# Closing stage of the fused GNN and segmented-LSTM kernel: attention coefficients and ordering across prefix-sum blocks

A Trainium2 kernel in raw Bass, reviewed for correctness before it was run.

## The reference

~~~python
import numpy as np
import jax
import jax.numpy as jnp
def _softmax(x, axis=-1):
    return jax.nn.softmax(x, axis=axis)
def _gelu(x):
    return jax.nn.gelu(x, approximate=True)
def _silu(x):
    return jax.nn.silu(x)
def _sigmoid(x):
    return jax.nn.sigmoid(x)
def _layernorm(x, axis=-1, eps=1e-05):
    m = jnp.mean(x, axis=axis, keepdims=True)
    v = jnp.var(x, axis=axis, keepdims=True)
    return (x - m) / jnp.sqrt(v + eps)
def _scatter_add(tgt, idx, src, axis=0):
    return tgt.at[idx].add(src)
def _segment_sum(src, seg, n):
    return jax.ops.segment_sum(src, seg, n)
kernel_name = 'mk_adj_ffn_d1_adj_r2_f2d2fd'
def setup_inputs(seed: int=0):
    np.random.seed(seed)
    _w = jnp.asarray
    def _rec_inputs():
        import jax
        import jax.numpy as jnp
        _gk = jax.random.key(seed)
        x = -8.776e-05 + 1 * jax.random.normal(jax.random.fold_in(_gk, 1), (10000, 128), jnp.float32)
        _w = (1.0 + jnp.arange(10000, dtype=jnp.float32)) ** (-0.5)
        _w = _w / _w.mean()
        _pij = jnp.clip(0.0016 * _w[:, None] * _w[None, :], 0.0, 1.0)
        _a = jax.random.uniform(jax.random.fold_in(_gk, 2), (10000, 10000)) < _pij
        _a = jnp.logical_or(_a, jnp.eye(10000, dtype=bool))
        _af = _a.astype(jnp.float32)
        _af = _af * jax.random.uniform(jax.random.fold_in(_gk, 3), (10000, 10000), jnp.float32, 0.05, 1)
        adj = _af
        return (x, adj)
    x, adj = _rec_inputs()
    def _L0_gnn_setup():
        import jax, jax.numpy as jnp
        import numpy as np
        N_USER = 10000
        N_ITEM = 10000
        HID = 128
        key = jax.random.key(seed)
        k1, k2, k3, k4, k5, k6, k7 = jax.random.split(key, 7)
        scale = 1.0 / np.sqrt(HID)
        return {'user_feat': jax.random.normal(k1, (N_USER, HID), dtype=jnp.float32), 'item_feat': jax.random.normal(k2, (N_ITEM, HID), dtype=jnp.float32), 'adj': jax.random.uniform(k3, (N_USER, N_ITEM), dtype=jnp.float32), 'W_item': jax.random.uniform(k4, (HID, HID), dtype=jnp.float32, minval=-scale, maxval=scale), 'b_item': jax.random.uniform(k5, (HID,), dtype=jnp.float32, minval=-scale, maxval=scale), 'W_user': jax.random.uniform(k6, (HID, HID), dtype=jnp.float32, minval=-scale, maxval=scale), 'b_user': jax.random.uniform(k7, (HID,), dtype=jnp.float32, minval=-scale, maxval=scale)}
    _L0_gnn_all = _L0_gnn_setup()
    _L0_gnn_in = {k: v for k, v in _L0_gnn_all.items() if k in ('item_feat', 'W_item', 'b_item', 'W_user', 'b_user')}
    del _L0_gnn_all
    def _L0_ffn_setup():
        import jax, jax.numpy as jnp
        import numpy as np
        B, T, D, H, L = (16, 2048, 128, 128, 2)
        def _lstm(x, W_ih, W_hh, b_ih, b_hh):
            x_proj = jnp.einsum('btd,gd->btg', x, W_ih) + b_ih + b_hh
            h0 = jnp.zeros((x.shape[0], W_hh.shape[1]), x.dtype)
            c0 = jnp.zeros_like(h0)
            def step(carry, xp):
                h, c = carry
                gates = xp + h @ W_hh.T
                i, f, g, o = jnp.split(gates, 4, axis=-1)
                c = jax.nn.sigmoid(f) * c + jax.nn.sigmoid(i) * jnp.tanh(g)
                h = jax.nn.sigmoid(o) * jnp.tanh(c)
                return ((h, c), h)
            _, hs = jax.lax.scan(step, (h0, c0), jnp.swapaxes(x_proj, 0, 1))
            return jnp.swapaxes(hs, 0, 1)
        key = jax.random.key(seed)
        ks = jax.random.split(key, 9)
        s = 1.0 / np.sqrt(H)
        u = lambda k, shape: jax.random.uniform(k, shape, jnp.float32, -s, s)
        return {'x': jax.random.normal(ks[0], (B, T, D), jnp.float32), 'W_ih': u(ks[1], (4 * H, D)), 'W_hh': u(ks[2], (4 * H, H)), 'b_ih': u(ks[3], (4 * H,)), 'b_hh': u(ks[4], (4 * H,)), 'W_lin': u(ks[5], (L, H)), 'b_lin': u(ks[6], (L,)), 'fw_att': jnp.full((1, H), 0.001, jnp.float32), 'bw_att': jnp.full((1, H), 0.001, jnp.float32)}
    _L0_ffn_all = _L0_ffn_setup()
    _L0_ffn_in = {k: v for k, v in _L0_ffn_all.items() if k in ('W_ih', 'W_hh', 'b_ih', 'b_hh', 'W_lin', 'b_lin', 'fw_att', 'bw_att')}
    del _L0_ffn_all
    return {'x': x, 'adj': adj, 'L0_gnn_item_feat': _L0_gnn_in['item_feat'], 'L0_gnn_W_item': _L0_gnn_in['W_item'], 'L0_gnn_b_item': _L0_gnn_in['b_item'], 'L0_gnn_W_user': _L0_gnn_in['W_user'], 'L0_gnn_b_user': _L0_gnn_in['b_user'], 'L0_ffn_W_ih': _L0_ffn_in['W_ih'], 'L0_ffn_W_hh': _L0_ffn_in['W_hh'], 'L0_ffn_b_ih': _L0_ffn_in['b_ih'], 'L0_ffn_b_hh': _L0_ffn_in['b_hh'], 'L0_ffn_W_lin': _L0_ffn_in['W_lin'], 'L0_ffn_b_lin': _L0_ffn_in['b_lin'], 'L0_ffn_fw_att': _L0_ffn_in['fw_att'], 'L0_ffn_bw_att': _L0_ffn_in['bw_att']}
def reference(x, adj, L0_gnn_item_feat, L0_gnn_W_item, L0_gnn_b_item, L0_gnn_W_user, L0_gnn_b_user, L0_ffn_W_ih, L0_ffn_W_hh, L0_ffn_b_ih, L0_ffn_b_hh, L0_ffn_W_lin, L0_ffn_b_lin, L0_ffn_fw_att, L0_ffn_bw_att):
    import jax
    import jax.numpy as jnp
    def _L0_gnn_ref(user_feat, item_feat, adj, W_item, b_item, W_user, b_user):
        import jax, jax.numpy as jnp
        import numpy as np
        N_USER = 10000
        N_ITEM = 10000
        HID = 128
        h = item_feat @ W_item.T + b_item
        b = user_feat @ W_user.T + b_user
        return jax.nn.relu(adj @ h + b)
    def _L0_ffn_ref(x, W_ih, W_hh, b_ih, b_hh, W_lin, b_lin, fw_att, bw_att):
        import jax, jax.numpy as jnp
        import numpy as np
        B, T, D, H, L = (16, 2048, 128, 128, 2)
        def _lstm(x, W_ih, W_hh, b_ih, b_hh):
            x_proj = jnp.einsum('btd,gd->btg', x, W_ih) + b_ih + b_hh
            h0 = jnp.zeros((x.shape[0], W_hh.shape[1]), x.dtype)
            c0 = jnp.zeros_like(h0)
            def step(carry, xp):
                h, c = carry
                gates = xp + h @ W_hh.T
                i, f, g, o = jnp.split(gates, 4, axis=-1)
                c = jax.nn.sigmoid(f) * c + jax.nn.sigmoid(i) * jnp.tanh(g)
                h = jax.nn.sigmoid(o) * jnp.tanh(c)
                return ((h, c), h)
            _, hs = jax.lax.scan(step, (h0, c0), jnp.swapaxes(x_proj, 0, 1))
            return jnp.swapaxes(hs, 0, 1)
        lstm_out = _lstm(x, W_ih, W_hh, b_ih, b_hh)
        logits = jnp.einsum('bth,lh->btl', lstm_out, W_lin) + b_lin
        g = jax.lax.stop_gradient(jnp.argmax(logits, axis=-1).astype(lstm_out.dtype))[..., None]
        w = g * lstm_out
        inc = jnp.cumsum(w, axis=1)
        prefix = inc - w
        suffix = inc[:, -1:, :] - inc
        return 2.0 * lstm_out + prefix * fw_att + suffix * bw_att
    x = x + _L0_gnn_ref(_layernorm(x, axis=-1), L0_gnn_item_feat, adj, L0_gnn_W_item, L0_gnn_b_item, L0_gnn_W_user, L0_gnn_b_user)
    x = x + _L0_ffn_ref(_layernorm(x, axis=-1)[None], L0_ffn_W_ih, L0_ffn_W_hh, L0_ffn_b_ih, L0_ffn_b_hh, L0_ffn_W_lin, L0_ffn_b_lin, L0_ffn_fw_att, L0_ffn_bw_att)[0]
    return x
_drawn_inputs = setup_inputs
def setup_inputs(seed=0):
    import zlib
    import numpy as np
    out = dict(_drawn_inputs(seed))
    spreads = {'L0_ffn_fw_att': (0.0010000000474974513, 0.6),
     'L0_ffn_bw_att': (0.0010000000474974513, 0.6)}
    factors = {}
    for name, (base, spread) in spreads.items():
        noise = np.random.default_rng([zlib.crc32(name.encode()), seed]).standard_normal(out[name].shape)
        drawn = base * np.exp(spread * noise) if base else spread * noise
        out[name] = jnp.asarray(drawn.astype(out[name].dtype))
    for name, factor in factors.items():
        out[name] = (out[name] * factor).astype(out[name].dtype)
    return out
~~~

## The kernel before

This version failed with a data race:

~~~text
RaceCondition: Single-core race (core 0)
WRITE(w_g) without proper synchronization with prior op READ(w_g) which is DVE instruction #1612, but this WRITE is only synchronized with DVE instructions through #1611.
Prior Instruction I-6016 : DVE TensorScalarPtr wait:S[fin_done]>=4 out=[dt.float32@x1_set:[[10000, 128], [1, 500]]] in=[dt.float32@w_g_set:[[500, 128], [1, 500]], dt.float32@mfw_set:[[1, 128], [1, 1]], dt.float32@x1_set:[[10000, 128], [1, 500]]] op0=AluOpType.mult reverse0=False op1=AluOpType.add reverse1=False apply_transpose=False is_tensor_scalar_addr=False is_scalar_tensor_tensor=True is_tensor_tensor_scan=False negate_second_output=False  update:S[fin_done]++1
Current Instruction I-6018 : DVE TensorScalarPtr wait:S[d_ready]>=2 out=[dt.float32@w_g_set:[[500, 128], [1, 500]]] in=[dt.float32@psD_set:[[512, 128], [1, 500]], dt.float32@thr_set:[[1, 128], [1, 1]], dt.float32@uh_set+556:[[10154, 128], [1, 500]]] op0=AluOpType.is_gt reverse0=False op1=AluOpType.mult reverse1=False apply_transpose=False is_tensor_scalar_addr=False is_scalar_tensor_tensor=True is_tensor_tensor_scan=False negate_second_output=False  update:S[fin_done]++1
~~~

~~~python
from contextlib import ExitStack
import concourse.bass as bass
from concourse import mybir
P = 128
N = 10000
HID = 128
NB = 20
BW = N // NB
CH = N // P
TAIL = N - CH * P
PIECES = 12
SLOTS = 4
SIZES = [CH // PIECES + (r < CH % PIECES) for r in range(PIECES)]
STARTS = [sum(SIZES[:r]) for r in range(PIECES)]
MAXC = max(SIZES)
SUB = 4
SW = BW // SUB
EPS = 1e-5
HANDOVER_TOL = 2.0 ** -19
GB = [0, 11, 17, NB]
K = [55, 100, 60]
W = [56, 50, 48]
T = [(GB[g + 1] - GB[g]) * BW for g in range(3)]
L = [T[g] // K[g] for g in range(3)]
STEPS = [W[g] + L[g] for g in range(3)]
OFF = [sum(W[:g + 1]) for g in range(3)]
FIRST_STEP = [sum(STEPS[:g]) for g in range(3)]
UHW = N + sum(W)
AT = dict(relu=1, x1=3, centre2=6, copy2=8, square2=9, var2=12, eps2=13, rstd2=14, diag2=18,
          bcast2=22, norm2=24, plus2=25, centre1=30, copy1=32, square1=33, var1=36, eps1=37,
          rstd1=38, diag1=42, bcast1=46, norm1=48)
STORE_AT = 10
A_BLOCKS = (12, 18)
A_SLOTS = [3 * i + 2 for i in range(26)]
B_SLOTS = [-1] + [2 * i + 1 for i in range(39)]
assert STEPS[0] == 6 * len(A_SLOTS) and STEPS[1] == 2 * len(B_SLOTS)
def group_of(block):
    return max(g for g in range(3) if GB[g] <= block)
def program(nc, xT, itemT, adj_main, adj_tail, w_itemT, b_item, w_userT, b_user, w_ihT, w_hhT,
            b_ih, b_hh, w_linT, b_lin, fw, bw, out):
    f32 = mybir.dt.float32
    i32 = mybir.dt.int32
    ALU = mybir.AluOpType
    ACT = mybir.ActivationFunctionType
    ds = bass.ds
    x1_dram = nc.dram_tensor("x1_copy", (P, N), f32).ap()
    u_dram = nc.dram_tensor("u_copy", (P, N), f32).ap()
    ctx = ExitStack()
    with ctx:
        def sb(name, shape, dt=f32):
            return ctx.enter_context(nc.sbuf_tensor(name, shape, dt))
        def sem(name):
            return ctx.enter_context(nc.semaphore(name))
        x1 = sb("x1", [P, N])
        uh = sb("uh", [P, UHW])
        hitem = sb("hitem", [P, (CH + 1) * HID])
        ring = sb("ring", [P, SLOTS, MAXC * BW])
        tail = sb("tail", [TAIL, BW])
        v = sb("v", [P, BW])
        xc = sb("xc", [P, BW])
        sq = sb("sq", [P, BW])
        un = sb("un", [P, BW])
        rl = un
        diag = sb("diag", [SW, SUB, SW])
        var = sb("var", [SW, SUB])
        rstd = sb("rstd", [SW, SUB])
        centre = sb("centre", [P, P])
        ident = sb("ident", [P, P])
        ones = sb("ones", [P, P])
        mean_col = sb("mean_col", [P, 1])
        minus_half = sb("minus_half", [P, 1])
        inv_rows = sb("inv_rows", [2, P])
        wi = sb("wi", [P, HID])
        wu = sb("wu", [P, HID])
        bi = sb("bi", [P, HID])
        bu = sb("bu", [P, 1])
        wx_raw = sb("wx_raw", [P, 4 * HID])
        wx = sb("wx", [P, 4 * HID])
        wh = sb("wh", [P, 4 * HID])
        bb = sb("bb", [2, 4 * HID])
        wl = sb("wl", [P, 2])
        bl = sb("bl", [P, 2])
        wd = sb("wd", [P, HID])
        wdc = sb("wdc", [P, 1])
        thr0 = sb("thr0", [P, 1])
        thr = sb("thr", [P, 1])
        fwc = sb("fwc", [P, 1])
        bwc = sb("bwc", [P, 1])
        fmb = sb("fmb", [P, 1])
        mfw = sb("mfw", [P, 1])
        KM = max(K)
        gt = sb("gt", [P, 4 * KM])
        fc = sb("fc", [P, KM])
        ig = sb("ig", [P, KM])
        C = sb("C", [P, KM])
        H = sb("H", [P, KM])
        th = sb("th", [P, KM])
        H0 = sb("H0", [P, KM])
        C0 = sb("C0", [P, KM])
        Hend = sb("Hend", [P, 1])
        Cend = sb("Cend", [P, 1])
        dif = sb("dif", [P, 2 * KM + 2])
        okmin = sb("okmin", [P, 3])
        okall = sb("okall", [P, 1])
        flag = sb("flag", [P, 1], i32)
        w_g = sb("w_g", [P, BW])
        inc = sb("inc", [P, BW])
        carry = sb("carry", [P, 1])
        total = sb("total", [P, 1])
        psG = ctx.enter_context(nc.psum_tensor("psG", [P, 2, 512], f32))
        psL = ctx.enter_context(nc.psum_tensor("psL", [P, 2, 512], f32))
        psO = ctx.enter_context(nc.psum_tensor("psO", [P, 2, 512], f32))
        psN = ctx.enter_context(nc.psum_tensor("psN", [P, 512], f32))
        psD = ctx.enter_context(nc.psum_tensor("psD", [P, 512], f32))
        w_in = sem("w_in")
        x_in0 = sem("x_in0")
        x_in1 = sem("x_in1")
        item_in = sem("item_in")
        adj_in = [sem(f"adj_in{s}") for s in range(SLOTS)]
        tail_in = sem("tail_in")
        tail_used = sem("tail_used")
        adj_used = sem("adj_used")
        x1_stored = sem("x1_stored")
        u_stored = sem("u_stored")
        const_ready = sem("const_ready")
        wx_psum = sem("wx_psum")
        prep = sem("prep")
        item_psum = sem("item_psum")
        item_ready = sem("item_ready")
        v_ready = sem("v_ready")
        v_used = sem("v_used")
        relu_done = sem("relu_done")
        x1_ready = sem("x1_ready")
        ln_centred = sem("ln_centred")
        ln_copied = sem("ln_copied")
        ln_squared = sem("ln_squared")
        ln_var = sem("ln_var")
        ln_eps = sem("ln_eps")
        ln_rstd = sem("ln_rstd")
        ln_diag = sem("ln_diag")
        ln_bcast = sem("ln_bcast")
        ln_out = sem("ln_out")
        u_ready = sem("u_ready")
        halo_ready = sem("halo_ready")
        z_ifg = sem("z_ifg")
        z_o = sem("z_o")
        t_ifg = sem("t_ifg")
        t_o = sem("t_o")
        th_ready = sem("th_ready")
        parts = sem("parts")
        c_ready = sem("c_ready")
        h_ready = sem("h_ready")
        h_saved = sem("h_saved")
        bound = sem("bound")
        dchain = sem("dchain")
        d_ready = sem("d_ready")
        t1_ready = sem("t1_ready")
        fstep = sem("fstep")
        fin_done = sem("fin_done")
        ok_ready = sem("ok_ready")
        ok_sum = sem("ok_sum")
        flag_ready = sem("flag_ready")
        g_in = sem("g_in")
        g_init = sem("g_init")
        g_z = sem("g_z")
        g_t = sem("g_t")
        g_parts = sem("g_parts")
        g_c = sem("g_c")
        g_th = sem("g_th")
        g_h = sem("g_h")
        g_copy = sem("g_copy")
        g_d = sem("g_d")
        g_t1 = sem("g_t1")
        g_f = sem("g_f")
        g_fin = sem("g_fin")
        out_ready = sem("out_ready")
        out_done = sem("out_done")
        N_WEIGHTS = 14
        X0 = BW
        QUADS = (CH + 1 + 3) // 4
        def item_rows(c):
            return P if c < CH else TAIL
        def ring_col(c):
            r = max(q for q in range(PIECES) if STARTS[q] <= c)
            return r, c - STARTS[r]
        def uh_steps(g, step):
            start = OFF[g] + GB[g] * BW - W[g] + step
            return uh[:, ds(start, K[g], L[g])]
        def slots_in(j_kind):
            return {"plain": [], "A": A_SLOTS, "B": B_SLOTS}[j_kind]
        block = ctx.enter_context(nc.Block())
        @block.sync
        def _(sp):
            sp.dma_start(uh[:, OFF[0]:OFF[0] + 2048], itemT[:, 0:2048]).then_inc(item_in, 16)
            sp.dma_start(uh[:, OFF[0] + 2048:OFF[0] + N], itemT[:, 2048:N]).then_inc(item_in, 16)
            def load_piece(j, r):
                sp.dma_start(ring[:, r % SLOTS, 0:SIZES[r] * BW],
                             adj_main[j, :, STARTS[r] * BW:(STARTS[r] + SIZES[r]) * BW])\
                    .then_inc(adj_in[r % SLOTS], 16)
            def store_block(j):
                g = group_of(j) if isinstance(j, int) else None
                sp.wait_ge(x1_ready, j + 1)
                sp.dma_start(x1_dram[:, ds(j * BW, BW)], x1[:, ds(j * BW, BW)]).then_inc(x1_stored, 16)
                return g
            def store_u(j, g):
                sp.wait_ge(u_ready, j + 1)
                sp.dma_start(u_dram[:, ds(j * BW, BW)], uh[:, ds(j * BW + OFF[g], BW)])\
                    .then_inc(u_stored, 16)
            def load_block(j, store_group, first=False):
                for r in range(PIECES):
                    if not (first and r < SLOTS):
                        sp.wait_ge(adj_used, PIECES * j + (r - SLOTS + 1))
                    load_piece(j, r)
                    if r == 0 and first:
                        sp.dma_start(tail[:, :], adj_tail[0]).then_inc(tail_in, 16)
                    if r == STORE_AT - 2 and j is not None:
                        if not (isinstance(j, int) and j == NB - 1):
                            sp.wait_ge(tail_used, j + 1)
                            sp.dma_start(tail[:, :], adj_tail[j + 1]).then_inc(tail_in, 16)
                    if r == STORE_AT and store_group is not None:
                        if not (isinstance(j, int) and j == 1):
                            sp.wait_ge(x1_stored, (j - 1) * 16)
                            sp.wait_ge(u_stored, (j - 1) * 16)
                        store_block(j - 1)
                        store_u(j - 1, store_group)
            load_block(0, None, first=True)
            load_block(1, 0)
            with nc.sync.Fori(2, GB[1] + 1) as j:
                load_block(j, 0)
            with nc.sync.Fori(GB[1] + 1, GB[2] + 1) as j:
                load_block(j, 1)
            for j in range(GB[2] + 1, NB):
                load_block(j, 2)
            sp.wait_ge(x1_stored, 16 * (NB - 1))
            sp.wait_ge(u_stored, 16 * (NB - 1))
            store_block(NB - 1)
            store_u(NB - 1, 2)
            sp.wait_ge(x1_stored, 16 * NB)
            sp.wait_ge(u_stored, 16 * NB)
            sp.wait_ge(flag_ready, 1)
            redo = sp.value_load(flag[0:1, 0:1], min_val=0, max_val=1)
            with sp.If(redo > 0):
                sp.dma_start(x1[:, :], x1_dram).then_inc(g_in, 16)
                sp.dma_start(hitem[:, 0:N], u_dram).then_inc(g_in, 16)
                sp.wait_ge(g_in, 32)
            for q in range(4):
                sp.wait_ge(out_ready, q + 1)
                sp.dma_start(out[:, q * N // 4:(q + 1) * N // 4], x1[:, q * N // 4:(q + 1) * N // 4])\
                    .then_inc(out_done, 16)
            sp.wait_ge(out_done, 64)
        @block.gpsimd
        def _(pool):
            pool.memset(ident[:, :], 0.0).then_inc(const_ready, 1)
            pool.memset(centre[:, :], -1.0 / HID).then_inc(const_ready, 1)
            pool.memset(ones[:, :], 1.0).then_inc(const_ready, 1)
            pool.memset(mean_col[:, :], 1.0 / HID).then_inc(const_ready, 1)
            pool.memset(minus_half[:, :], -0.5).then_inc(const_ready, 1)
            pool.memset(inv_rows[:, :], 1.0 / HID).then_inc(const_ready, 1)
            pool.memset(uh[:, 0:OFF[0]], 0.0).then_inc(const_ready, 1)
            pool.wait_ge(const_ready, 7)
            for m, d in ((ident, 1.0), (centre, 1.0 - 1.0 / HID)):
                pool.affine_select(out=m[:, :], in_=m[:, :], compare_op=ALU.not_equal, fill=d,
                                   base=0, pattern=[[-1, P]], channel_multiplier=1)\
                    .then_inc(const_ready, 1)
            def square(m):
                pool.wait_ge(ln_copied, m + 1)
                pool.tensor_tensor(sq[:, :], xc[:, :], xc[:, :], ALU.mult).then_inc(ln_squared, 1)
            def inv_std(m):
                pool.wait_ge(ln_eps, m + 1)
                pool.tensor_tensor(rstd[:, :], var[:, :], minus_half[0:SW, :].to_broadcast([SW, SUB]),
                                   ALU.pow).then_inc(ln_rstd, 1)
            def plus_one(j, g):
                pool.wait_ge(ln_out, j + 1)
                pool.tensor_tensor(uh[:, ds(j * BW + OFF[g], BW)], un[:, :],
                                   ones[:, 0:1].to_broadcast([P, BW]), ALU.add)\
                    .then_inc(u_ready, 1)
            def t1(f, g, n):
                pool.wait_ge(h_saved, n)
                pool.tensor_tensor(x1[:, f * BW:(f + 1) * BW], x1[:, f * BW:(f + 1) * BW],
                                   uh[:, OFF[g] + f * BW:OFF[g] + (f + 1) * BW], ALU.add).then_inc(t1_ready, 1)
            square(0)
            inv_std(0)
            square(1)
            inv_std(1)
            def body(j, g, both=True):
                square(2 * j)
                inv_std(2 * j)
                plus_one(j - 1, g)
                if both:
                    square(2 * j + 1)
                    inv_std(2 * j + 1)
            with nc.gpsimd.Fori(1, GB[1] + 1) as j:
                body(j, 0)
            with nc.gpsimd.Fori(GB[1] + 1, GB[2] + 1) as j:
                body(j, 1)
            body(NB - 2, 2)
            body(NB - 1, 2, both=False)
            square(2 * NB - 1)
            inv_std(2 * NB - 1)
            plus_one(NB - 1, 2)
            pool.wait_ge(x1_stored, 16 * NB)
            for f in range(NB):
                t1(f, group_of(f), L[0] + L[1] + L[2])
            pool.wait_ge(flag_ready, 1)
            redo = pool.value_load(flag[0:1, 0:1], min_val=0, max_val=1)
            with pool.If(redo > 0):
                pool.wait_ge(g_copy, N)
                for g in range(3):
                    with nc.gpsimd.Fori(GB[g], GB[g + 1]) as f:
                        pool.tensor_tensor(x1[:, ds(f * BW, BW)], x1[:, ds(f * BW, BW)],
                                           uh[:, ds(f * BW + OFF[g], BW)], ALU.add).then_inc(g_t1, 1)
        @block.scalar
        def _(act):
            act.dma_start(wi[:, :], w_itemT).then_inc(w_in, 16)
            act.dma_start(bi[:, :], b_item[0:1, :].to_broadcast([P, HID])).then_inc(w_in, 16)
            act.dma_start(x1[:, 0:X0], xT[:, 0:X0]).then_inc(x_in0, 16)
            act.dma_start(wu[:, :], w_userT).then_inc(w_in, 16)
            act.dma_start(bu[:, :], b_user).then_inc(w_in, 16)
            act.dma_start(wx_raw[:, :], w_ihT).then_inc(w_in, 16)
            act.dma_start(wh[:, :], w_hhT).then_inc(w_in, 16)
            act.dma_start(bb[0:1, :], b_ih).then_inc(w_in, 16)
            act.dma_start(bb[1:2, :], b_hh).then_inc(w_in, 16)
            act.dma_start(wl[:, :], w_linT).then_inc(w_in, 16)
            act.dma_start(bl[:, :], b_lin[0:1, :].to_broadcast([P, 2])).then_inc(w_in, 16)
            act.dma_start(fwc[:, :], fw).then_inc(w_in, 16)
            act.dma_start(bwc[:, :], bw).then_inc(w_in, 16)
            act.dma_start(x1[:, X0:N], xT[:, X0:N]).then_inc(x_in1, 16)
            def relu(j):
                act.wait_ge(adj_used, PIECES * (j + 1))
                if isinstance(j, int) and j == NB - 1:
                    act.wait_ge(u_ready, j)
                else:
                    act.wait_ge(v_ready, j + 2)
                nc.scalar.activation(rl[:, :], psG[:, j % 2, 0:BW], ACT.Relu, bias=bu[:, 0:1])\
                    .then_inc(relu_done, 1)
            def copy_centred(m, reader, count):
                act.wait_ge(ln_centred, m + 1)
                if reader is not None:
                    act.wait_ge(reader, count)
                nc.scalar.activation(xc[:, :], psN[:, 0:BW], ACT.Copy).then_inc(ln_copied, 1)
            def lstm(g, n, par):
                k = K[g]
                act.wait_ge(z_ifg, n + 1)
                nc.scalar.activation(gt[:, 0:3 * k], psL[:, par, 0:3 * k], ACT.Tanh).then_inc(t_ifg, 1)
                act.wait_ge(z_o, n + 1)
                nc.scalar.activation(gt[:, 3 * k:4 * k], psO[:, par, 0:k], ACT.Tanh).then_inc(t_o, 1)
                act.wait_ge(c_ready, n + 1)
                nc.scalar.activation(th[:, 0:k], C[:, 0:k], ACT.Tanh, scale=0.5).then_inc(th_ready, 1)
            def body(j, kind, step0, has2=True, has1=True):
                g = {"plain": 0, "A": 0, "B": 1}[kind]
                slots = slots_in(kind)
                for c in range(-1, CH):
                    if has2 and c == AT["relu"]:
                        relu(j - 1)
                    if has2 and c == AT["copy2"]:
                        copy_centred(2 * j, v_ready, j + 1)
                    if has1 and c == AT["copy1"]:
                        copy_centred(2 * j + 1, ln_out if has2 else v_ready, j if has2 else 1)
                    if c in slots:
                        i = slots.index(c)
                        lstm(g, step0 + i, i % 2)
            copy_centred(0, None, 0)
            body(0, "plain", 0, has2=False)
            with nc.scalar.Fori(1, A_BLOCKS[0]) as j:
                body(j, "plain", 0)
            with nc.scalar.Fori(A_BLOCKS[0], A_BLOCKS[1]) as j:
                body(j, "A", (j - A_BLOCKS[0]) * len(A_SLOTS))
            body(NB - 2, "B", FIRST_STEP[1])
            body(NB - 1, "B", FIRST_STEP[1] + len(B_SLOTS), has1=False)
            relu(NB - 1)
            copy_centred(2 * NB - 1, ln_out, NB - 1)
            with nc.scalar.Fori(0, STEPS[2] // 2) as i:
                lstm(2, FIRST_STEP[2] + 2 * i, 0)
                lstm(2, FIRST_STEP[2] + 2 * i + 1, 1)
            if STEPS[2] % 2:
                lstm(2, FIRST_STEP[2] + STEPS[2] - 1, 0)
            act.wait_ge(flag_ready, 1)
            redo = act.value_load(flag[0:1, 0:1], min_val=0, max_val=1)
            with act.If(redo > 0):
                with nc.scalar.Fori(0, N) as t:
                    act.wait_ge(g_z, t + 1)
                    nc.scalar.activation(gt[:, 0:4], psL[:, 0, 0:4], ACT.Tanh).then_inc(g_t, 1)
                    act.wait_ge(g_c, t + 1)
                    nc.scalar.activation(th[:, 0:1], C[:, 0:1], ACT.Tanh, scale=0.5).then_inc(g_th, 1)
        @block.tensor
        def _(pe):
            def centre_rows(j, reader, count):
                if reader is not None:
                    pe.wait_ge(reader, count)
                pe.matmul(psN[:, 0:BW], centre[:, :], x1[:, ds(j * BW, BW)], start=True, stop=True)\
                    .then_inc(ln_centred, 1)
            def variance(m):
                pe.wait_ge(ln_squared, m + 1)
                for s in range(SUB):
                    last = pe.matmul(psN[0:SW, s:s + 1], sq[:, s * SW:(s + 1) * SW], mean_col[:, :],
                                     start=True, stop=True)
                last.then_inc(ln_var, 1)
            def broadcast(m):
                pe.wait_ge(ln_diag, m + 1)
                pe.matmul(psN[:, 0:BW], ones[0:SW, :], diag[:, :, :].rearrange("p s w -> p (s w)"),
                          start=True, stop=True).then_inc(ln_bcast, 1)
            def lstm(g, n, step, par, early=False):
                k = K[g]
                if early:
                    pe.wait_ge(h_ready, n + g + 1)
                else:
                    pe.wait_ge(t_o, n - 1)
                def gate(q):
                    return psL[:, par, q * k:(q + 1) * k] if q < 3 else psO[:, par, 0:k]
                for q in range(4):
                    pe.matmul(gate(q), wx[:, q * HID:(q + 1) * HID], uh_steps(g, step),
                              start=(q in (0, 3)), stop=False, skip_group_check=True)
                pe.wait_ge(h_ready, n + g + 1)
                for q in (0, 1, 2, 3):
                    last = pe.matmul(gate(q), wh[:, q * HID:(q + 1) * HID], H[:, 0:k], start=False, stop=True, skip_group_check=True)
                    if q == 2:
                        last.then_inc(z_ifg, 1)
                last.then_inc(z_o, 1)
            def body(j, kind, step0, has2=True, has1=True):
                g = {"plain": 0, "A": 0, "B": 1}[kind]
                slots = slots_in(kind)
                def slot(c):
                    if c in slots:
                        i = slots.index(c)
                        lstm(g, FIRST_STEP[g] + step0 + i, step0 + i, i % 2, early=(i < 2))
                slot(-1)
                pe.wait_ge(tail_in, 16 * (j + 1))
                pe.wait_ge(v_ready, j + 1)
                pe.matmul(psG[:, j % 2, 0:BW], wu[:, :], v[:, :], start=True, stop=False).then_inc(v_used, 1)
                pe.matmul(psG[:, j % 2, 0:BW], hitem[0:TAIL, CH * HID:(CH + 1) * HID], tail[:, :],
                          start=False, stop=False).then_inc(tail_used, 1)
                for c in range(CH):
                    r, i = ring_col(c)
                    if i == 0:
                        pe.wait_ge(adj_in[r % SLOTS], 16 * (PIECES // SLOTS * j + r // SLOTS + 1))
                    mm = pe.matmul(psG[:, j % 2, 0:BW], hitem[:, c * HID:(c + 1) * HID],
                                   ring[:, r % SLOTS, i * BW:(i + 1) * BW], start=False, stop=(c == CH - 1))
                    if i == SIZES[r] - 1:
                        mm.then_inc(adj_used, 1)
                    if has2 and c == AT["centre2"]:
                        pe.wait_ge(x1_ready, j)
                        centre_rows(j - 1, v_ready, j + 1)
                    if has2 and c == AT["var2"]:
                        variance(2 * j)
                    if has2 and c == AT["bcast2"]:
                        broadcast(2 * j)
                    if has1 and c == AT["centre1"]:
                        centre_rows(j + 1, ln_out if has2 else v_ready, j if has2 else 1)
                    if has1 and c == AT["var1"]:
                        variance(2 * j + 1)
                    if has1 and c == AT["bcast1"]:
                        broadcast(2 * j + 1)
                    slot(c)
            pe.wait_ge(const_ready, 9)
            pe.wait_ge(x_in0, 16)
            centre_rows(0, None, 0)
            pe.wait_ge(w_in, 16 * 12)
            pe.wait_ge(item_in, 32)
            for q in range(QUADS):
                if q >= 2:
                    pe.wait_ge(item_ready, q - 1)
                for c in range(4 * q, min(4 * q + 4, CH + 1)):
                    rows = item_rows(c)
                    last = pe.matmul(psL[0:rows, q % 2, (c % 4) * HID:(c % 4 + 1) * HID],
                                     uh[:, OFF[0] + c * P:OFF[0] + c * P + rows], wi[:, :],
                                     start=True, stop=True)
                last.then_inc(item_psum, 1)
                if q == 2:
                    variance(0)
                if q == 6:
                    broadcast(0)
            pe.wait_ge(item_ready, QUADS - 1)
            pe.matmul(psD[:, :], centre[:, :], wx_raw[:, :], start=True, stop=False)
            pe.matmul(psD[:, :], inv_rows[:, :], bb[:, :], start=False, stop=True).then_inc(wx_psum, 1)
            pe.wait_ge(item_ready, QUADS + 1)
            pe.wait_ge(x_in1, 16)
            body(0, "plain", 0, has2=False)
            with nc.tensor.Fori(1, A_BLOCKS[0]) as j:
                body(j, "plain", 0)
            pe.wait_ge(prep, 14)
            with nc.tensor.Fori(A_BLOCKS[0], A_BLOCKS[1]) as j:
                body(j, "A", (j - A_BLOCKS[0]) * len(A_SLOTS))
            pe.wait_ge(halo_ready, 2)
            body(NB - 2, "B", 0)
            body(NB - 1, "B", len(B_SLOTS), has1=False)
            pe.wait_ge(x1_ready, NB)
            centre_rows(NB - 1, ln_out, NB - 1)
            variance(2 * NB - 1)
            broadcast(2 * NB - 1)
            pe.wait_ge(u_ready, NB)
            with nc.tensor.Fori(0, STEPS[2] // 2) as i:
                lstm(2, FIRST_STEP[2] + 2 * i, 2 * i, 0)
                lstm(2, FIRST_STEP[2] + 2 * i + 1, 2 * i + 1, 1)
            if STEPS[2] % 2:
                lstm(2, FIRST_STEP[2] + STEPS[2] - 1, STEPS[2] - 1, 0)
            pe.wait_ge(prep, 14)
            pe.wait_ge(h_saved, sum(L))
            for f in range(NB):
                g = group_of(f)
                if f:
                    pe.wait_ge(fin_done, 5 * f - 4)
                pe.matmul(psD[:, 0:BW], wd[:, :], uh[:, OFF[g] + f * BW:OFF[g] + (f + 1) * BW],
                          start=True, stop=True).then_inc(d_ready, 1)
            pe.wait_ge(ok_ready, 1)
            pe.matmul(psN[:, 0:1], ones[:, :], okall[:, :], start=True, stop=True).then_inc(ok_sum, 1)
            pe.wait_ge(flag_ready, 1)
            redo = pe.value_load(flag[0:1, 0:1], min_val=0, max_val=1)
            with pe.If(redo > 0):
                pe.wait_ge(g_in, 32)
                with nc.tensor.Fori(0, N) as t:
                    pe.wait_ge(g_h, t + 1)
                    for q in range(4):
                        pe.matmul(psL[:, 0, q:q + 1], wx[:, q * HID:(q + 1) * HID], hitem[:, ds(t, 1)],
                                  start=True, stop=False)
                        last = pe.matmul(psL[:, 0, q:q + 1], wh[:, q * HID:(q + 1) * HID], H[:, 0:1],
                                         start=False, stop=True)
                    last.then_inc(g_z, 1)
                pe.wait_ge(g_copy, N)
                for g in range(3):
                    with nc.tensor.Fori(GB[g], GB[g + 1]) as f:
                        pe.wait_ge(g_f, 5 * f + 1)
                        pe.matmul(psD[:, 0:BW], wd[:, :], uh[:, ds(f * BW + OFF[g], BW)],
                                  start=True, stop=True).then_inc(g_d, 1)
        @block.vector
        def _(dve):
            dve.memset(C[:, :], 0.0).then_inc(prep, 1)
            dve.memset(H[:, :], 0.0).then_inc(h_ready, 1)
            dve.memset(carry[:, :], 0.0).then_inc(prep, 1)
            def eps(m):
                dve.wait_ge(ln_var, m + 1)
                dve.tensor_scalar(var[:, :], psN[0:SW, 0:SUB], EPS, None, ALU.add).then_inc(ln_eps, 1)
            def diagonal(m):
                dve.wait_ge(ln_rstd, m + 1)
                dve.tensor_tensor(diag[:, :, :], ident[0:SW, 0:SW].unsqueeze(1).to_broadcast([SW, SUB, SW]),
                                  rstd[:, :].unsqueeze(2).to_broadcast([SW, SUB, SW]), ALU.mult)\
                    .then_inc(ln_diag, 1)
            def norm1(m, j):
                dve.wait_ge(ln_bcast, m + 1)
                if not (isinstance(j, int) and j == 0):
                    dve.wait_ge(v_used, j)
                dve.tensor_tensor(v[:, :], xc[:, :], psN[:, 0:BW], ALU.mult).then_inc(v_ready, 1)
            def norm2(m):
                dve.wait_ge(ln_bcast, m + 1)
                dve.tensor_tensor(un[:, :], xc[:, :], psN[:, 0:BW], ALU.mult).then_inc(ln_out, 1)
            def add_relu(j):
                dve.wait_ge(relu_done, j + 1)
                dve.tensor_tensor(x1[:, ds(j * BW, BW)], x1[:, ds(j * BW, BW)], rl[:, :], ALU.add)\
                    .then_inc(x1_ready, 1)
            def lstm(g, n, step, kind):
                k = K[g]
                dve.wait_ge(t_ifg, n + 1)
                dve.scalar_tensor_tensor(fc[:, 0:k], gt[:, k:2 * k], 1.0, C[:, 0:k], ALU.add, ALU.mult)\
                    .then_inc(parts, 1)
                dve.scalar_tensor_tensor(ig[:, 0:k], gt[:, 0:k], 1.0, gt[:, 2 * k:3 * k], ALU.add, ALU.mult)\
                    .then_inc(parts, 1)
                dve.wait_ge(parts, 2 * n + 2)
                dve.scalar_tensor_tensor(C[:, 0:k], fc[:, 0:k], 0.5, ig[:, 0:k], ALU.mult, ALU.add)\
                    .then_inc(c_ready, 1)
                dve.wait_ge(t_o, n + 1)
                dve.wait_ge(th_ready, n + 1)
                h_step = dve.scalar_tensor_tensor(H[:, 0:k], gt[:, 3 * k:4 * k], 1.0, th[:, 0:k],
                                                  ALU.add, ALU.mult)
                if kind == "boundary":
                    h_step.then_inc(bound, 1)
                    dve.wait_ge(bound, g + 1)
                    if g == 0:
                        dve.memset(C[:, 0:1], 0.0).then_inc(dchain, 1)
                        dve.memset(H[:, 0:1], 0.0).then_inc(h_ready, 1)
                        dve.wait_ge(dchain, 1)
                        dve.wait_ge(h_ready, n + g + 2)
                    dve.tensor_copy(C0[:, 0:k], C[:, 0:k]).then_inc(dchain, 1)
                    save = dve.tensor_copy(H0[:, 0:k], H[:, 0:k])
                    save.then_inc(dchain if g == 0 else h_ready, 1)
                else:
                    h_step.then_inc(h_ready, 1)
                if kind == "main":
                    dve.wait_ge(h_ready, n + g + 2)
                    dve.tensor_copy(uh_steps(g, step), H[:, 0:k]).then_inc(h_saved, 1)
            def compare(g, last_step):
                k = K[g]
                dve.wait_ge(c_ready, last_step + 1)
                dve.wait_ge(h_ready, last_step + g + 2)
                dve.wait_ge(dchain, 3 + g)
                n = 0
                pairs = [(H[:, 0:k - 1], H0[:, 1:k]), (C[:, 0:k - 1], C0[:, 1:k])]
                if g:
                    pairs += [(Hend[:, :], H0[:, 0:1]), (Cend[:, :], C0[:, 0:1])]
                def link(ins):
                    ins.then_inc(fstep, 1)
                    fcount[0] += 1
                for a, b in pairs:
                    w = a.shape[1]
                    link(dve.tensor_tensor(dif[:, n:n + w], a, b, ALU.subtract))
                    n += w
                dve.wait_ge(fstep, fcount[0])
                link(dve.tensor_tensor(dif[:, 0:n], dif[:, 0:n], dif[:, 0:n], ALU.mult))
                dve.wait_ge(fstep, fcount[0])
                link(dve.tensor_scalar(dif[:, 0:n], dif[:, 0:n], HANDOVER_TOL ** 2, None, ALU.is_le))
                dve.wait_ge(fstep, fcount[0])
                link(dve.tensor_reduce(okmin[:, g:g + 1], dif[:, 0:n], mybir.AxisListType.X, ALU.min))
                link(dve.tensor_copy(Hend[:, :], H[:, k - 1:k]))
                link(dve.tensor_copy(Cend[:, :], C[:, k - 1:k]))
                dve.wait_ge(fstep, fcount[0])
                if g < 2:
                    dve.memset(C[:, :], 0.0).then_inc(fstep, 1)
                    fcount[0] += 1
                    dve.wait_ge(fstep, fcount[0])
                    dve.memset(H[:, :], 0.0).then_inc(h_ready, 1)
            fcount = [0]
            def body(j, kind, step0, has2=True, has1=True, kinds=None):
                g = {"plain": 0, "A": 0, "B": 1}[kind]
                slots = slots_in(kind)
                for c in range(-1, CH):
                    if has2 and c == AT["x1"]:
                        add_relu(j - 1)
                    if has2 and c == AT["eps2"]:
                        eps(2 * j)
                    if has2 and c == AT["diag2"]:
                        diagonal(2 * j)
                    if has2 and c == AT["norm2"]:
                        norm2(2 * j)
                    if has1 and c == AT["eps1"]:
                        eps(2 * j + 1)
                    if has1 and c == AT["diag1"]:
                        diagonal(2 * j + 1)
                    if has1 and c == AT["norm1"]:
                        norm1(2 * j + 1, j + 1)
                    if c in slots:
                        i = slots.index(c)
                        lstm(g, FIRST_STEP[g] + step0 + i, step0 + i, kinds(i))
            dve.wait_ge(w_in, 16 * 12)
            dve.wait_ge(const_ready, 9)
            def item_copy(q):
                dve.wait_ge(item_psum, q + 1)
                for c0, c1, rows in ([(4 * q, min(4 * q + 4, CH), P)] + ([(CH, CH + 1, TAIL)] if q == QUADS - 1 else [])):
                    n = c1 - c0
                    a = (c0 % 4) * HID
                    last = dve.tensor_tensor(
                        hitem[0:rows, c0 * HID:c1 * HID].rearrange("p (c h) -> p c h", h=HID),
                        psL[0:rows, q % 2, a:a + n * HID].rearrange("p (c h) -> p c h", h=HID),
                        bi[0:rows, :].unsqueeze(1).to_broadcast([rows, n, HID]), ALU.add)
                    last.then_inc(item_ready, 1)
            for q in range(QUADS):
                item_copy(q)
                if q == 2:
                    eps(0)
                if q == 4:
                    diagonal(0)
                if q == 6:
                    norm1(0, 0)
            dve.wait_ge(wx_psum, 1)
            dve.tensor_scalar(wx[:, 0:2 * HID], psD[:, 0:2 * HID], 0.5, None, ALU.mult).then_inc(prep, 1)
            dve.tensor_scalar(wx[:, 2 * HID:3 * HID], psD[:, 2 * HID:3 * HID], 1.0, None, ALU.mult).then_inc(prep, 1)
            dve.tensor_scalar(wx[:, 3 * HID:4 * HID], psD[:, 3 * HID:4 * HID], 0.5, None, ALU.mult).then_inc(prep, 1)
            dve.tensor_scalar(wh[:, 0:2 * HID], wh[:, 0:2 * HID], 0.25, None, ALU.mult).then_inc(prep, 1)
            dve.tensor_scalar(wh[:, 2 * HID:3 * HID], wh[:, 2 * HID:3 * HID], 0.5, None, ALU.mult).then_inc(prep, 1)
            dve.tensor_scalar(wh[:, 3 * HID:4 * HID], wh[:, 3 * HID:4 * HID], 0.25, None, ALU.mult).then_inc(prep, 1)
            dve.tensor_tensor(wdc[:, :], wl[:, 1:2], wl[:, 0:1], ALU.subtract).then_inc(prep, 1)
            dve.tensor_tensor(thr0[:, :], bl[:, 0:1], bl[:, 1:2], ALU.subtract).then_inc(prep, 1)
            dve.tensor_tensor(fmb[:, :], fwc[:, :], bwc[:, :], ALU.subtract).then_inc(prep, 1)
            dve.tensor_scalar(mfw[:, :], fwc[:, :], -1.0, None, ALU.mult).then_inc(prep, 1)
            dve.wait_ge(prep, 12)
            dve.tensor_scalar(wd[:, :], ones[:, :], wdc[:, 0:1], None, ALU.mult).then_inc(prep, 1)
            dve.tensor_scalar(thr[:, :], thr0[:, :], 2.0, None, ALU.mult).then_inc(prep, 1)
            dve.wait_ge(prep, 14)
            body(0, "plain", 0, has2=False)
            with nc.vector.Fori(1, A_BLOCKS[0]) as j:
                body(j, "plain", 0)
            nA = len(A_SLOTS)
            mixed = A_BLOCKS[0] + W[0] // nA
            with nc.vector.Fori(A_BLOCKS[0], mixed) as j:
                body(j, "A", (j - A_BLOCKS[0]) * nA, kinds=lambda i: "run-in")
            e0 = OFF[0] + T[0]
            dve.wait_ge(u_ready, GB[1])
            dve.tensor_copy(uh[:, e0:e0 + W[1]], uh[:, e0 - W[1]:e0]).then_inc(halo_ready, 1)
            dve.wait_ge(halo_ready, 1)
            dve.wait_ge(u_stored, 16 * (mixed - 1))
            b0 = W[0] - (mixed - A_BLOCKS[0]) * nA
            body(mixed, "A", (mixed - A_BLOCKS[0]) * nA,
                 kinds=lambda i: "run-in" if i < b0 - 1 else "boundary" if i == b0 - 1 else "main")
            with nc.vector.Fori(mixed + 1, A_BLOCKS[1]) as j:
                body(j, "A", (j - A_BLOCKS[0]) * nA, kinds=lambda i: "main")
            compare(0, STEPS[0] - 1)
            e1 = OFF[1] + T[0] + T[1]
            dve.wait_ge(u_ready, GB[2])
            dve.tensor_copy(uh[:, e1:e1 + W[2]], uh[:, e1 - W[2]:e1]).then_inc(halo_ready, 1)
            body(NB - 2, "B", 0, kinds=lambda i: "run-in")
            dve.wait_ge(u_stored, 16 * GB[2])
            b1 = W[1] - len(B_SLOTS)
            body(NB - 1, "B", len(B_SLOTS), has1=False,
                 kinds=lambda i: "run-in" if i < b1 - 1 else "boundary" if i == b1 - 1 else "main")
            compare(1, STEPS[0] + STEPS[1] - 1)
            add_relu(NB - 1)
            eps(2 * NB - 1)
            diagonal(2 * NB - 1)
            norm2(2 * NB - 1)
            s2 = FIRST_STEP[2]
            pairs_in = (W[2] - 2) // 2
            with nc.vector.Fori(0, pairs_in) as i:
                lstm(2, s2 + 2 * i, 2 * i, "run-in")
                lstm(2, s2 + 2 * i + 1, 2 * i + 1, "run-in")
            lstm(2, s2 + W[2] - 2, W[2] - 2, "run-in")
            lstm(2, s2 + W[2] - 1, W[2] - 1, "boundary")
            dve.wait_ge(u_stored, 16 * NB)
            with nc.vector.Fori(W[2], STEPS[2]) as i:
                lstm(2, i + s2, i, "main")
            compare(2, sum(STEPS) - 1)
            dve.wait_ge(fstep, fcount[0])
            dve.tensor_reduce(okall[:, :], okmin[:, :], mybir.AxisListType.X, ALU.min).then_inc(ok_ready, 1)
            def finish(cols, hist, ready, t1, done, st, n0, f):
                dve.wait_ge(ready, f + 1)
                ins = dve.scalar_tensor_tensor(w_g[:, :], psD[:, 0:BW], thr[:, 0:1], hist, ALU.is_gt, ALU.mult)
                ins.then_inc(st, 1)
                dve.wait_ge(st, n0 + 1)
                dve.tensor_tensor_scan(inc[:, :], w_g[:, :], w_g[:, :], carry[:, 0:1], ALU.add, ALU.bypass)\
                    .then_inc(st, 1)
                dve.wait_ge(st, n0 + 2)
                dve.tensor_copy(carry[:, :], inc[:, BW - 1:BW]).then_inc(st, 1)
                dve.wait_ge(t1, f + 1)
                dve.scalar_tensor_tensor(cols, inc[:, :], fmb[:, 0:1], cols, ALU.mult, ALU.add).then_inc(st, 1)
                dve.wait_ge(st, n0 + 4)
                dve.scalar_tensor_tensor(cols, w_g[:, :], mfw[:, 0:1], cols, ALU.mult, ALU.add).then_inc(st, 1)
            for f in range(NB):
                g = group_of(f)
                finish(x1[:, f * BW:(f + 1) * BW], uh[:, OFF[g] + f * BW:OFF[g] + (f + 1) * BW],
                       d_ready, t1_ready, fin_done, fin_done, 5 * f, f)
            dve.wait_ge(ok_sum, 1)
            dve.wait_ge(fin_done, 5 * NB)
            dve.tensor_scalar(flag[:, :], psN[:, 0:1], float(P) - 0.5, None, ALU.is_lt).then_inc(flag_ready, 1)
            dve.wait_ge(flag_ready, 1)
            redo = dve.value_load(flag[0:1, 0:1], min_val=0, max_val=1)
            with dve.If(redo > 0):
                dve.memset(C[:, 0:1], 0.0).then_inc(g_init, 1)
                dve.memset(carry[:, :], 0.0).then_inc(g_f, 1)
                dve.wait_ge(g_init, 1)
                dve.wait_ge(g_f, 1)
                dve.memset(H[:, 0:1], 0.0).then_inc(g_h, 1)
                for g in range(3):
                    with nc.vector.Fori(GB[g] * BW, GB[g + 1] * BW) as t:
                        dve.wait_ge(g_t, t + 1)
                        dve.scalar_tensor_tensor(fc[:, 0:1], gt[:, 1:2], 1.0, C[:, 0:1], ALU.add, ALU.mult)\
                            .then_inc(g_parts, 1)
                        dve.scalar_tensor_tensor(ig[:, 0:1], gt[:, 0:1], 1.0, gt[:, 2:3], ALU.add, ALU.mult)\
                            .then_inc(g_parts, 1)
                        dve.wait_ge(g_parts, 2 * t + 2)
                        dve.scalar_tensor_tensor(C[:, 0:1], fc[:, 0:1], 0.5, ig[:, 0:1], ALU.mult, ALU.add)\
                            .then_inc(g_c, 1)
                        dve.wait_ge(g_th, t + 1)
                        dve.scalar_tensor_tensor(H[:, 0:1], gt[:, 3:4], 1.0, th[:, 0:1], ALU.add, ALU.mult)\
                            .then_inc(g_h, 1)
                        dve.wait_ge(g_h, t + 2)
                        dve.tensor_copy(uh[:, ds(t + OFF[g], 1)], H[:, 0:1]).then_inc(g_copy, 1)
                dve.wait_ge(g_copy, N)
                for g in range(3):
                    with nc.vector.Fori(GB[g], GB[g + 1]) as f:
                        finish(x1[:, ds(f * BW, BW)], uh[:, ds(f * BW + OFF[g], BW)],
                               g_d, g_t1, g_f, g_f, 5 * f + 1, f)
                dve.wait_ge(g_f, 5 * NB + 1)
            dve.tensor_tensor(total[:, :], carry[:, :], bwc[:, :], ALU.mult).then_inc(prep, 1)
            dve.wait_ge(prep, 15)
            for q in range(4):
                dve.tensor_scalar(x1[:, q * N // 4:(q + 1) * N // 4], x1[:, q * N // 4:(q + 1) * N // 4],
                                  total[:, 0:1], None, ALU.add).then_inc(out_ready, 1)
def kernel(x, adj, L0_gnn_item_feat, L0_gnn_W_item, L0_gnn_b_item, L0_gnn_W_user, L0_gnn_b_user,
           L0_ffn_W_ih, L0_ffn_W_hh, L0_ffn_b_ih, L0_ffn_b_hh, L0_ffn_W_lin, L0_ffn_b_lin,
           L0_ffn_fw_att, L0_ffn_bw_att):
    import numpy as np
    import concourse.bacc as bacc
    from concourse.bass_utils import run_bass_kernel_spmd
    adjT = np.asarray(adj).T
    main = adjT[:CH * P].reshape(CH, P, NB, BW).transpose(2, 1, 0, 3).reshape(NB, P, CH * BW)
    short = adjT[CH * P:].reshape(TAIL, NB, BW).transpose(1, 0, 2)
    host = [
        ("xT", np.asarray(x).T), ("itemT", np.asarray(L0_gnn_item_feat).T),
        ("adj_main", main), ("adj_tail", short),
        ("w_itemT", np.asarray(L0_gnn_W_item).T), ("b_item", np.asarray(L0_gnn_b_item).reshape(1, HID)),
        ("w_userT", np.asarray(L0_gnn_W_user).T), ("b_user", np.asarray(L0_gnn_b_user).reshape(HID, 1)),
        ("w_ihT", np.asarray(L0_ffn_W_ih).T), ("w_hhT", np.asarray(L0_ffn_W_hh).T),
        ("b_ih", np.asarray(L0_ffn_b_ih).reshape(1, 4 * HID)), ("b_hh", np.asarray(L0_ffn_b_hh).reshape(1, 4 * HID)),
        ("w_linT", np.asarray(L0_ffn_W_lin).T), ("b_lin", np.asarray(L0_ffn_b_lin).reshape(1, 2)),
        ("fw", np.asarray(L0_ffn_fw_att).reshape(HID, 1)), ("bw", np.asarray(L0_ffn_bw_att).reshape(HID, 1)),
    ]
    nc = bacc.Bacc("TRN2", target_bir_lowering=False, num_devices=1)
    arrays, args = {}, []
    for name, a in host:
        a = np.ascontiguousarray(a)
        arrays[f"in_{name}"] = a
        args.append(nc.dram_tensor(f"in_{name}", a.shape, mybir.dt.from_np(a.dtype), kind="ExternalInput").ap())
    out = nc.dram_tensor("out_0", (HID, N), mybir.dt.float32, kind="ExternalOutput").ap()
    program(nc, *args, out)
    r = run_bass_kernel_spmd(nc, [arrays], core_ids=[0])
    return np.ascontiguousarray(r.results[0]["out_0"].T)
~~~

## The change

The LSTM history is kept as twice the hidden state, so the forward and backward attention coefficients are now halved: `mfw` is -fw/2, `hbw` is bw/2 and `fmb` is their combination (fw-bw)/2. `finish` waits for the previous block's last Vector instruction before it reuses `w_g` and `inc`. The counts on `prep` move up by one to cover the extra setup instruction.

~~~diff
--- before.py
+++ after.py
@@ -85,8 +85,9 @@
         thr0 = sb("thr0", [P, 1])
         thr = sb("thr", [P, 1])
         fwc = sb("fwc", [P, 1])
         bwc = sb("bwc", [P, 1])
+        hbw = sb("hbw", [P, 1])
         fmb = sb("fmb", [P, 1])
         mfw = sb("mfw", [P, 1])
         KM = max(K)
         gt = sb("gt", [P, 4 * KM])
@@ -476,9 +477,9 @@
             pe.wait_ge(x_in1, 16)
             body(0, "plain", 0, has2=False)
             with nc.tensor.Fori(1, A_BLOCKS[0]) as j:
                 body(j, "plain", 0)
-            pe.wait_ge(prep, 14)
+            pe.wait_ge(prep, 15)
             with nc.tensor.Fori(A_BLOCKS[0], A_BLOCKS[1]) as j:
                 body(j, "A", (j - A_BLOCKS[0]) * len(A_SLOTS))
             pe.wait_ge(halo_ready, 2)
             body(NB - 2, "B", 0)
@@ -492,9 +493,9 @@
                 lstm(2, FIRST_STEP[2] + 2 * i, 2 * i, 0)
                 lstm(2, FIRST_STEP[2] + 2 * i + 1, 2 * i + 1, 1)
             if STEPS[2] % 2:
                 lstm(2, FIRST_STEP[2] + STEPS[2] - 1, STEPS[2] - 1, 0)
-            pe.wait_ge(prep, 14)
+            pe.wait_ge(prep, 15)
             pe.wait_ge(h_saved, sum(L))
             for f in range(NB):
                 g = group_of(f)
                 if f:
@@ -656,14 +657,15 @@
             dve.tensor_scalar(wh[:, 2 * HID:3 * HID], wh[:, 2 * HID:3 * HID], 0.5, None, ALU.mult).then_inc(prep, 1)
             dve.tensor_scalar(wh[:, 3 * HID:4 * HID], wh[:, 3 * HID:4 * HID], 0.25, None, ALU.mult).then_inc(prep, 1)
             dve.tensor_tensor(wdc[:, :], wl[:, 1:2], wl[:, 0:1], ALU.subtract).then_inc(prep, 1)
             dve.tensor_tensor(thr0[:, :], bl[:, 0:1], bl[:, 1:2], ALU.subtract).then_inc(prep, 1)
-            dve.tensor_tensor(fmb[:, :], fwc[:, :], bwc[:, :], ALU.subtract).then_inc(prep, 1)
-            dve.tensor_scalar(mfw[:, :], fwc[:, :], -1.0, None, ALU.mult).then_inc(prep, 1)
+            dve.tensor_scalar(mfw[:, :], fwc[:, :], -0.5, None, ALU.mult).then_inc(prep, 1)
+            dve.tensor_scalar(hbw[:, :], bwc[:, :], 0.5, None, ALU.mult).then_inc(prep, 1)
             dve.wait_ge(prep, 12)
+            dve.scalar_tensor_tensor(fmb[:, :], mfw[:, :], -1.0, hbw[:, :], ALU.mult, ALU.subtract).then_inc(prep, 1)
             dve.tensor_scalar(wd[:, :], ones[:, :], wdc[:, 0:1], None, ALU.mult).then_inc(prep, 1)
             dve.tensor_scalar(thr[:, :], thr0[:, :], 2.0, None, ALU.mult).then_inc(prep, 1)
-            dve.wait_ge(prep, 14)
+            dve.wait_ge(prep, 15)
             body(0, "plain", 0, has2=False)
             with nc.vector.Fori(1, A_BLOCKS[0]) as j:
                 body(j, "plain", 0)
             nA = len(A_SLOTS)
@@ -707,8 +709,10 @@
             compare(2, sum(STEPS) - 1)
             dve.wait_ge(fstep, fcount[0])
             dve.tensor_reduce(okall[:, :], okmin[:, :], mybir.AxisListType.X, ALU.min).then_inc(ok_ready, 1)
             def finish(cols, hist, ready, t1, done, st, n0, f):
+                if not (isinstance(n0, int) and n0 == 0):
+                    dve.wait_ge(st, n0)
                 dve.wait_ge(ready, f + 1)
                 ins = dve.scalar_tensor_tensor(w_g[:, :], psD[:, 0:BW], thr[:, 0:1], hist, ALU.is_gt, ALU.mult)
                 ins.then_inc(st, 1)
                 dve.wait_ge(st, n0 + 1)
@@ -755,10 +759,10 @@
                     with nc.vector.Fori(GB[g], GB[g + 1]) as f:
                         finish(x1[:, ds(f * BW, BW)], uh[:, ds(f * BW + OFF[g], BW)],
                                g_d, g_t1, g_f, g_f, 5 * f + 1, f)
                 dve.wait_ge(g_f, 5 * NB + 1)
-            dve.tensor_tensor(total[:, :], carry[:, :], bwc[:, :], ALU.mult).then_inc(prep, 1)
-            dve.wait_ge(prep, 15)
+            dve.tensor_tensor(total[:, :], carry[:, :], hbw[:, :], ALU.mult).then_inc(prep, 1)
+            dve.wait_ge(prep, 16)
             for q in range(4):
                 dve.tensor_scalar(x1[:, q * N // 4:(q + 1) * N // 4], x1[:, q * N // 4:(q + 1) * N // 4],
                                   total[:, 0:1], None, ALU.add).then_inc(out_ready, 1)
 def kernel(x, adj, L0_gnn_item_feat, L0_gnn_W_item, L0_gnn_b_item, L0_gnn_W_user, L0_gnn_b_user,
~~~

## The check

The check is the build for the chip, then a run in the instruction-level simulator with its race detector on. The run must end, and the outputs must be finite and agree with the reference within bounds. The ways it can end:

A. it passes
B. a data race: two accesses to the same memory (SBUF, PSUM or DRAM) that nothing orders, a PSUM bank conflict among them
C. a semaphore race: a wait that different increments can meet, or an increment or clear that is not ordered with a wait and can change what the wait sees
D. deadlock or hang: instructions wait on each other for ever, whether the build finds the cycle, the simulator stops, or the run times out
E. NaN or inf turns up in an output or on the way
F. wrong values: finite, but they differ from the reference by more than the check allows
G. a read of memory that was never written or still holds another tile's data, or an access out of bounds
H. the build refuses the kernel: no space, an operand or instruction that the hardware rules do not allow, or a check of the builder such as low-precision accumulation
I. the chip stops the program with an error

## The review, before the run

**The reported race.** `finish` for block f issues five Vector instructions, each incrementing `st`. The last one reads `w_g`, and the next block's first one overwrites it. The old code had synchronised only through the fourth. The new `dve.wait_ge(st, n0)` with n0 = 5f waits for all five of block f-1. Block 0 skips it, since nothing precedes it.

**Rest of `finish`.**
- `inc`: the scan rewrites it after `st` >= 5f+1, so its readers in block f-1 are done.
- `carry`: the copy waits for `st` >= 5f+2, and the next scan starts after all five increments.
- `cols`: Pool's write is covered by `t1_ready` >= f+1, and the second read-modify-write waits for 5f+4.
- `psD`: PE waits for `fin_done` >= 5f-4, which is the `w_g` instruction of block f-1, its only reader. Vector waits for `d_ready` >= f+1.

**After the loop.** `dve.wait_ge(fin_done, 5 * NB)` precedes the flag, `total` and the output adds. Each output quarter is stored after its own `out_ready` count. The final `out_done` wait is 64 for four DMAs.

**Counts on `prep`.**
- The memsets of C and carry give 2, wx 5, wh 8, `wdc` 9, `thr0` 10, `mfw` 11 and `hbw` 12.
- The wait for 12 therefore covers both inputs of `fmb`.
- `fmb`, `wd` and `thr` then give 13, 14 and 15, matching all three waits for 15.
- `total` gives 16, matching the last wait. No engine but Vector and PE waits on `prep`.

**Numerics.**
- H = (tanh(o/2)+1)·tanh(c) = 2h and C = 2c. The 0.25/0.5 scaling of `wh`, the doubled `thr` and `scale=0.5` agree with that.
- `t1` adds H, which is the 2·lstm_out term.
- The scan holds 2·inc, so the remainder is inc2·(fw-bw)/2 - w2·fw/2 + total2·bw/2.
- `fmb` = mfw·(-1) - hbw = fw/2 - bw/2, which is right.
- The bias enters through u+1 and the centred `wx`. Because LayerNorm output sums to zero, this gives exactly b_ih+b_hh.
- Strict `is_gt` resolves an argmax tie to index 0, as the reference does.

**Segments.** T/K gives L = 100, 30, 25, and the steps are 156, 80, 73. Halos sit at columns 5556–5605 and 8606–8653, just before the group bases 5606 and 8654. They are copied before main steps overwrite u. `h_saved` totals 155, as PE and Pool expect.

**PSUM.** In `lstm`, `start` on q=0 clears the psL bank, so q=1 and q=2 overwrite on first touch, and q=3 has its own bank. The Trainium skill's PSUM page describes this clear-bits-not-data rule. 3K is at most 300 columns.

**Space.** SBUF use is about 210,700 bytes per partition before padding, `hbw` adding four bytes. The Trainium skill's SBUF page gives about 208 KiB usable (212,992 bytes), so it fits with little room.

**Least trust: the fallback under `redo`.** It runs only if a handover differs by more than 2^-19. With gates near one half, the error after 48 to 56 run-in steps should be far below that.
- If taken, `finish` starts from n0 = 5f+1, matching the `carry` memset's one increment and PE's `g_f` wait.
- H is rewritten only after the `g_parts` wait, which follows the previous history copy in Vector order.
- It looks correct, but its 10,000 serial steps would be long to simulate.

The scan's `ALU.bypass` must return its left operand for a cumulative sum. That is the ordinary meaning, but the earlier failing run never checked values.

Everything before the second `finish` block already ran under the detector, and the edits do not weaken any ordering there.

Chances: A 0.81, B 0.05, C 0.01, D 0.03, E 0.01, F 0.06, G 0.01, H 0.02, I 0.00.

Forecast: A

## The result

The version passed the check.

## Why

**`w_g` between blocks.** The earlier run decides this place. The prior read in the tool message waits for `S[fin_done]>=4`. That is `n0 + 4` with `n0 = 0`, so it is block 0's fifth instruction. The current write waits for `S[d_ready]>=2`, which is `f + 1` with f = 1, so it is block 1's first instruction.

Nothing covered the fifth instruction. Vector's own last wait on `fin_done` was for four increments. PE gave the second `d_ready` after `pe.wait_ge(fin_done, 5 * f - 4)`, which is 1. The message says the same: synchronised "only" through #1611, while the read is #1612.

The new `dve.wait_ge(st, n0)` asks for 5 at block 1 and 5f in general, which is every instruction of the earlier blocks. A wait of `n0 - 1` would have left the same race.

**No new cycle.** The count 5f comes from Vector instructions that stand earlier in the code. PE's matmul for block f needs only 5f-4, so it does not need anything that the new wait holds back. Had PE waited for 5f+1, it would have needed the instruction that waits for its own `d_ready`.

**`inc`, `carry`, `cols`.** Once the block starts after 5f increments, the scan's wait for `n0 + 1` and the copy's wait for `n0 + 2` leave no reader of the previous block open. The two updates of `cols` are ordered by `dve.wait_ge(st, n0 + 4)`. Pool's addition is ordered before them by `dve.wait_ge(t1, f + 1)`.

**Counts on `prep`.** The memsets of `C` and `carry` give 2, `wx` brings it to 5, `wh` to 8, then `wdc` 9, `thr0` 10, `mfw` 11 and `hbw` 12. So `dve.wait_ge(prep, 12)` covers both inputs of the new `fmb`. Then `fmb`, `wd` and `thr` make 15, and `total` makes 16. Had the last wait stayed at 15, it would already have been met before `total` was written, and the reads of `total` would have had no order (not run).

**Coefficients.** `H` holds 2h, because `(tanh + 1) * tanh` is never halved. The scan therefore sums 2w. The reference is 2h + inc·(fw-bw) - w·fw + total·bw, so each coefficient on a doubled sum must be half.

`mfw` is -fw/2 and `hbw` is bw/2. `fmb` is `mfw * -1 - hbw`, that is (fw-bw)/2. The term `t1` adds 2h once and needs no factor. The previous version applied whole coefficients to doubled sums. Its run stopped at the race, so whether the check would have rejected its values is not shown.

**What the evidence does not settle.** The result does not say whether `redo` was taken, so the fallback may be not run. Neither half of the change was run alone. How much error in the prefix and suffix terms the check allows is not shown either.

## On a chip

The chip's own `Tanh` values affect the result and the handover comparison against `HANDOVER_TOL`, which decides `redo`. This rests on the Trainium skill's page "ScalarE: Activation LUTs", by which the functions are table cubics built to an error budget, and on the code. No chip run is shown.

## The review in hindsight

The forecast was right. The deciding step was reading the tool message as the fifth instruction of one block against the first of the next, and seeing that "The new `dve.wait_ge(st, n0)` with n0 = 5f waits for all five of block f-1". The recount of `prep` to 12, 15 and 16 and the algebra on doubled history closed the other two changed places.

The doubt about `ALU.bypass` in the scan was fair, since the earlier failing run had not reached a comparison of values. The pass supports the reading that it returns its left operand only as far as the check's bounds are sensitive to those terms.

One sentence claims a little more than was shown: "Everything before the second `finish` block already ran under the detector". The message places Vector at that point, but does not say how far the other engines had come, and the fallback lies after it.

## What to carry to other kernels

When a chain of instructions on one engine is repeated over the same buffers, check the link from the last instruction of one repeat to the first of the next. The waits inside the chain need not cover it, and here the detector reported exactly that gap on one engine. When an increment is added to a counting semaphore, recount every later wait on it, above all the last one, which an old value can already satisfy. A run that stops at a race says nothing about values, so check scale factors separately.
